# A change to a kernel

A Trainium2 kernel in Tile for eight cores. Each change is traced through the code before it is run; then its result is given, and at the end why.

## The inputs

From the reference program:

~~~python
kernel_name = 'mk_cond_seq_d2_seqx_r4_787b85'
~~~

The reference program's inputs, by name, type and shape, before any split over the cores:

~~~text
x: bfloat16 [2, 1024, 288]
cond_1152: bfloat16 [2, 288]
L0_cond_W_qkv: bfloat16 [288, 864]
L0_cond_b_qkv: bfloat16 [864]
L0_cond_W_proj: bfloat16 [288, 288]
L0_cond_b_proj: bfloat16 [288]
L0_cond_W_fc1: bfloat16 [288, 1152]
L0_cond_b_fc1: bfloat16 [1152]
L0_cond_W_fc2: bfloat16 [1152, 288]
L0_cond_b_fc2: bfloat16 [288]
L0_cond_W_ada: bfloat16 [288, 1728]
L0_cond_b_ada: bfloat16 [1728]
L1_cond_w_adaln: bfloat16 [288, 1728]
L1_cond_b_adaln: bfloat16 [1728]
L1_cond_w_qkv: bfloat16 [288, 864]
L1_cond_b_qkv: bfloat16 [864]
L1_cond_w_proj: bfloat16 [288, 288]
L1_cond_b_proj: bfloat16 [288]
L1_cond_w_gate: bfloat16 [288, 4]
L1_cond_w1: bfloat16 [4, 288, 1152]
L1_cond_b1: bfloat16 [4, 1152]
L1_cond_w2: bfloat16 [4, 1152, 288]
L1_cond_b2: bfloat16 [4, 288]
~~~

## The kernel

This version passes the check below. Lines that stand in the diff are not repeated here, as marked.

~~~python
import concourse.bass as bass
import concourse.tile as tile
from concourse import mybir
from concourse.libnrt import PhysicalAddress, logical_to_physical_core_id
from concourse.masks import make_identity
F32 = mybir.dt.float32
F16 = mybir.dt.float16
BF16 = mybir.dt.bfloat16
ACTF = mybir.ActivationFunctionType
OP = mybir.AluOpType
AX = mybir.AxisListType
# ... lines 12 to 20 stand in the diff
    node = arm.node_id_4
    base = arm.logical % 128 - arm.logical % 8
    addr = [PhysicalAddress.from_phys(logical_to_physical_core_id(base + r, node, trn_type="TRN2"))
            for r in range(8)]
    return arm.logical % 8, addr
def kk(k):
    return 97 if k == 2 else 96
def kernel(tc, ins, outs):
    nc = tc.nc
    with tc.tile_pool(name="w", bufs=1) as W, tc.tile_pool(name="act", bufs=1) as A, \
            tc.tile_pool(name="tmp", bufs=3) as T, \
            tc.tile_pool(name="ps_s", bufs=2, space=PSUM) as PS, \
            tc.tile_pool(name="ps_o", bufs=1, space=PSUM) as PO, \
            tc.tile_pool(name="ps_m", bufs=2, space=PSUM) as PM:
        Kernel(tc, nc, ins, outs[0], W, A, T, PS, PO, PM).run()
class Kernel:
    def __init__(self, tc, nc, ins, out, W, A, T, PS, PO, PM):
# ... lines 38 to 98 stand in the diff
        for k in range(3):
            nc.tensor.matmul(ps[:, 0:288], lhsT=self.scb[0:kk(k), k, :],
                             rhs=self.ada_w[l][0:kk(k), k, j * 288:(j + 1) * 288], start=(k == 0), stop=(k == 2))
# ... lines 102 to 323 stand in the diff
            self.dma(eng, t[0:72], w.rearrange("(k p) n -> p k n", p=72))
# ... lines 325 to 344 stand in the diff
            L1["w1"], L1["w2"], L1["b2"] = [], [], []
            for e in range(4):
                L1["w1"].append(self.load_aug(nc.sync, "w1_%d" % e, ins[p1 + "w1"][e], ins[p1 + "b1"][e:e + 1], 1152))
                t = W.tile([128, 9, 288], BF16, name="w2_%d" % e)
                self.dma(nc.sync, t[:], ins[p1 + "w2"][e].rearrange("(k p) n -> p k n", p=128))
                L1["w2"].append(t)
# ... lines 351 to 455 stand in the diff
~~~

## The check

Each version is built for the chip and then run in the instruction-level simulator with its race detector on. The run must end, and the outputs must be finite and agree with the reference within bounds. A version can fail by a data race, a semaphore race, a deadlock, NaN or inf, wrong values, a read of memory that it has not written, or a refusal by the build. The simulator fills memory that was never written with NaN and refuses most reads of bytes that still belong to an earlier tile. Tile gives a tile its slot at its first write; tiles of one tag take their slots in the order in which the code first writes them, while other ready work may be reordered; a deadlock over slots is found when the kernel is built.

## Change 1, to the kernel above

~~~diff
--- before.py
+++ after.py
@@ -12,9 +12,10 @@
 PSUM = bass.MemoryType.PSUM
 SHIFT = 30.0
 QS = 18 ** -0.5
-KV_V = 1024
-KV_W = 1024 + 2 * 304
+KV_V = 512
+KV_W = 512 + 304
 GELU = ACTF.Gelu_apprx_tanh
+LOOK = 2
 def input_shard_spec():
     return {"x": ("core_a", ("core_b", "hbm"), None), "cond_1152": ("core_a", None)}
 def chip_peers(arm):
@@ -38,61 +39,82 @@
         self.tc, self.nc, self.ins, self.out = tc, nc, ins, out
         self.W, self.A, self.T, self.PS, self.PO, self.PM = W, A, T, PS, PO, PM
         self.gate_dep = None
-    def mps(self):
-        return self.PM.tile([128, 512], F32, name="ps_m", tag="m")
+        self.last_gelu = None
+    def mps(self, dt=F32, n=512):
+        return self.PM.tile([128, n], dt, name="ps_m", tag="m")
+    def order(self, later, earlier, sync=False):
+        self.tc.add_manual_dep(
+            later.ins, earlier.ins.name,
+            mybir.DependencyInfo(mybir.DependencyClass.Sync if sync else mybir.DependencyClass.NoSync,
+                                 mybir.DependencyReason.DATA), reason="order")
     def dma(self, eng, out, in_):
         d = eng.dma_start(out=out, in_=in_)
         if self.gate_dep is not None:
-            self.tc.add_manual_dep(d.ins, self.gate_dep.ins.name,
-                                   mybir.DependencyInfo(mybir.DependencyClass.Sync, mybir.DependencyReason.DATA),
-                                   reason="hold back")
+            self.order(d, self.gate_dep, sync=True)
         return d
     def load_aug(self, eng, name, w, b, n, tag=None):
         t = self.W.tile([97, 3, n], BF16, name=name, tag=tag or name)
         self.dma(eng, t[0:96, :, :], w.rearrange("(k p) n -> p k n", p=96))
         self.dma(eng, t[96:97, 2, :], b)
         return t
-    def ln(self, src, xh, n=2):
+    def load_qkv(self, l, w, b, engs):
+        self.dma(engs[0], self.qkv_w[l][0:96], w.rearrange("(k p) n -> p k n", p=96))
+        self.dma(engs[1], self.qkv_w[l][96:97, 2, 576:864], b[None, 576:864])
+        with self.nc.allow_non_contiguous_dma(reason="16 short runs per bias row"):
+            for i in range(2):
+                self.dma(engs[1], self.wqk[l][96:97, 2, i, :, :].rearrange("p q (h d) -> p (q h) d", d=32)[:, :, 0:18],
+                         b[None, 288 * i:288 * (i + 1)].rearrange("o (h d) -> o h d", d=18))
+    def clear_qk(self, l, eng):
+        w = self.wqk[l]
+        eng.memset(w[:], 0.0)
+        for i, v in enumerate((-SHIFT / QS, 1.0)):
+            eng.memset(w[96:97, 2, i, :, :].rearrange("p q (h d) -> p (q h) d", d=32)[:, :, 18:19], v)
+    def pad_qk(self, l, engs):
+        w, src = self.wqk[l], self.qkv_w[l]
+        for n, (i, q) in enumerate((i, q) for i in range(2) for q in range(4)):
+            engs[n % len(engs)].tensor_copy(
+                w[0:96, :, i, q, :].rearrange("p k (h d) -> p k h d", d=32)[:, :, :, 0:18],
+                src[0:96, :, i * 288 + q * 72:i * 288 + (q + 1) * 72].rearrange("p k (h d) -> p k h d", d=18))
+    def act_set_exp(self):
+        p = self.nc.scalar.preload_act_table_set("natural_log_exp_and_others")
+        if self.last_gelu is not None:
+            self.order(p, self.last_gelu)
+    def ln(self, src, xh):
         nc, T = self.nc, self.T
-        st = T.tile([128, n, 6], F32, name="st", tag="st")
-        mv = T.tile([128, n, 2], F32, name="mv", tag="mv")
-        rs = T.tile([128, n], F32, name="rs", tag="rs")
-        for i in range(n):
-            nc.vector.bn_stats(st[:, i, :], src[:, i, :])
-            nc.vector.bn_aggr(mv[:, i, :], st[:, i, :])
-        nc.scalar.activation(rs[:], mv[:, :, 1], ACTF.Ln, bias=self.eps[:])
+        st = T.tile([128, 6], F32, name="st", tag="st")
+        mv = T.tile([128, 2], F32, name="mv", tag="mv")
+        rs = T.tile([128, 1], F32, name="rs", tag="rs")
+        nc.vector.bn_stats(st[:], src)
+        nc.vector.bn_aggr(mv[:], st[:])
+        nc.scalar.activation(rs[:], mv[:, 1:2], ACTF.Ln, bias=self.eps[:])
         nc.scalar.activation(rs[:], rs[:], ACTF.Exp, scale=-0.5)
-        for i in range(n):
-            nc.vector.tensor_scalar(xh[:, i, :], src[:, i, :], mv[:, i, 0:1], rs[:, i:i + 1], OP.subtract, OP.mult)
+        nc.vector.tensor_scalar(xh, src, mv[:, 0:1], rs[:], OP.subtract, OP.mult)
     def transpose_mod(self, xh, hT, ss, o):
         nc = self.nc
-        ps = self.PM.tile([96, 3, 256], F16, name="ps_t", tag="m")
+        ps = self.PM.tile([96, 3, 128], F16, name="ps_t", tag="m")
         for c in range(3):
-            for t in range(2):
-                nc.tensor.transpose(ps[:, c, t * 128:(t + 1) * 128], xh[:, t, c * 96:(c + 1) * 96], self.ident[:])
+            nc.tensor.transpose(ps[:, c, :], xh[:, c * 96:(c + 1) * 96], self.ident[:])
         for c in range(3):
-            if c == 1:
-                nc.scalar.activation(hT[0:96, c, :], ps[:, c, :], ACTF.Identity,
-                                     bias=ss[:, o + c:o + c + 1], scale=ss[:, o + 3 + c:o + 4 + c])
-            else:
-                nc.vector.tensor_scalar(hT[0:96, c, :], ps[:, c, :],
-                                        ss[:, o + 3 + c:o + 4 + c], ss[:, o + c:o + c + 1], OP.mult, OP.add)
-    def ada_cols(self, l):
+            nc.vector.tensor_scalar(hT[0:96, c, :], ps[:, c, :],
+                                    ss[:, o + 3 + c:o + 4 + c], ss[:, o + c:o + c + 1], OP.mult, OP.add)
+    def new_hT(self, name):
+        t = self.A.tile([97, 3, 128], F16, name=name)
+        self.nc.gpsimd.memset(t[96:97, 2, :], 1.0)
+        return t
+    def ada_cols(self, l, o):
         nc = self.nc
         w = self.ada_w[l]
-        ss = self.W.tile([96, 12], F32, name="ss%d" % l)
-        for half, js in enumerate(((0, 1), (3, 4))):
-            ps = self.mps()
-            for jj, j in enumerate(js):
-                for c in range(3):
-                    for k in range(3):
-                        nc.tensor.matmul(ps[0:96, jj * 3 + c:jj * 3 + c + 1],
-                                         lhsT=w[0:kk(k), k, j * 288 + c * 96:j * 288 + c * 96 + 96],
-                                         rhs=self.sc[0:kk(k), k:k + 1], start=(k == 0), stop=(k == 2))
-            o = half * 6
-            nc.vector.tensor_copy(ss[:, o:o + 3], ps[0:96, 0:3])
-            nc.vector.tensor_scalar(ss[:, o + 3:o + 6], ps[0:96, 3:6], 1.0, None, OP.add)
-        return ss
+        ss = self.ss[l]
+        ps = self.mps()
+        for jj in range(2):
+            j = jj + o // 2
+            for c in range(3):
+                for k in range(3):
+                    nc.tensor.matmul(ps[0:96, jj * 3 + c:jj * 3 + c + 1],
+                                     lhsT=w[0:kk(k), k, j * 288 + c * 96:j * 288 + c * 96 + 96],
+                                     rhs=self.sc[0:kk(k), k:k + 1], start=(k == 0), stop=(k == 2))
+        nc.vector.tensor_copy(ss[:, o:o + 3], ps[0:96, 0:3])
+        nc.vector.tensor_scalar(ss[:, o + 3:o + 6], ps[0:96, 3:6], 1.0, None, OP.add)
     def ada_gate(self, l, j):
         nc = self.nc
         ps = self.mps()
@@ -102,222 +124,302 @@
         gt = self.W.tile([128, 288], F32, name="g%d_%d" % (l, j))
         nc.vector.tensor_copy(gt[:], ps[:, 0:288])
         return gt
-    def pad_qk(self, l, engs):
-        w, src = self.wqk[l], self.qkv_w[l]
+    def qkv(self, l, t, hT, act_help):
+        nc = self.nc
+        own = self.kv[l][t][0]
+        psk = self.mps()
         for q in range(4):
-            for i in range(2):
-                engs[q].tensor_copy(
-                    w[:, :, i, q, :].rearrange("p k (h d) -> p k h d", d=32)[:, :, :, 0:18],
-                    src[:, :, i * 288 + q * 72:i * 288 + (q + 1) * 72].rearrange("p k (h d) -> p k h d", d=18))
-    def q_quad(self, l, q, hT):
-        nc = self.nc
-        ps = self.mps()
+            for k in range(3):
+                nc.tensor.matmul(psk[:, q * 128:(q + 1) * 128], lhsT=self.wqk[l][0:kk(k), k, 1, q, :],
+                                 rhs=hT[0:kk(k), k, :], start=(k == 0 and q == 0), stop=(k == 2),
+                                 skip_group_check=True)
+        nc.vector.tensor_copy(own[:, 0:512], psk[:])
+        yield
+        psv = self.mps()
         for k in range(3):
-            nc.tensor.matmul(ps[:, 0:256], lhsT=self.wqk[l][0:kk(k), k, 0, q, :], rhs=hT[0:kk(k), k, :],
+            nc.tensor.matmul(psv[:, 0:288], lhsT=hT[0:kk(k), k, :], rhs=self.qkv_w[l][0:kk(k), k, 576:864],
                              start=(k == 0), stop=(k == 2))
+        nc.vector.tensor_copy(own[:, KV_V:].rearrange("p (h d) -> p h d", d=19)[:, :, 0:18],
+                              psv[:, 0:288].rearrange("p (h d) -> p h d", d=18))
+        yield
+        psq = self.mps()
+        for q in range(4):
+            for k in range(3):
+                nc.tensor.matmul(psq[:, q * 128:(q + 1) * 128], lhsT=self.wqk[l][0:kk(k), k, 0, q, :],
+                                 rhs=hT[0:kk(k), k, :], start=(k == 0 and q == 0), stop=(k == 2),
+                                 skip_group_check=True)
         for j in range(4):
             r = slice(32 * j, 32 * j + 32)
-            if j % 2:
-                nc.scalar.copy(self.qm[r, q, j, :], ps[r, 0:256])
+            dst, src = self.qm[t][r, :, j, :], psq[r, :].rearrange("p (q n) -> p q n", n=128)
+            if j % 2 and act_help:
+                nc.scalar.copy(dst, src)
             else:
-                nc.vector.tensor_copy(self.qm[r, q, j, :], ps[r, 0:256])
-    def k_quad(self, l, q, hT, kv):
-        nc = self.nc
-        ps = self.mps()
-        for k in range(3):
-            nc.tensor.matmul(ps[:, 0:256], lhsT=self.wqk[l][0:kk(k), k, 1, q, :], rhs=hT[0:kk(k), k, :],
-                             start=(k == 0), stop=(k == 2))
-        nc.vector.tensor_copy(kv[:, q * 256:(q + 1) * 256], ps[:, 0:256])
-    def v_tile(self, l, t, hT, kv):
-        nc = self.nc
-        ps = self.mps()
-        for k in range(3):
-            nc.tensor.matmul(ps[:, 0:288], lhsT=hT[0:kk(k), k, t * 128:(t + 1) * 128],
-                             rhs=self.qkv_w[l][0:kk(k), k, 576:864], start=(k == 0), stop=(k == 2))
-        dst = kv[:, KV_V + t * 304:KV_V + (t + 1) * 304].rearrange("p (h d) -> p h d", d=19)[:, :, 0:18]
-        nc.vector.tensor_copy(dst, ps[:, 0:288].rearrange("p (h d) -> p h d", d=18))
-    def S(self, u):
-        nc = self.nc
-        b, q, pr = self.units[u]
-        kv = self.kv[b]
-        sp = self.PS.tile([128, 2, 512], F32, name="s_ps", tag="s")
-        for t in range(2):
-            for hh in range(2):
-                nc.tensor.matmul(sp[:, hh, t * 256:(t + 1) * 256],
-                                 lhsT=kv[:, q * 256 + t * 128:q * 256 + (t + 1) * 128],
-                                 rhs=self.qm[:, q, 2 * pr + hh, :], start=True, stop=True)
-        pt = self.T.tile([128, 2, 512], BF16, name="pt", tag="pt")
-        nc.scalar.activation(pt[:], sp[:], ACTF.Exp, bias=self.nshift[:], scale=QS)
-        self.pts[u] = pt
-    def PV(self, u):
-        nc = self.nc
-        b, q, pr = self.units[u]
-        kv, pt = self.kv[b], self.pts.pop(u)
-        last = None
-        for hh in range(2):
-            h = 4 * q + 2 * pr + hh
-            half, hl = h // 8, h % 8
-            for t in range(2):
-                for qt in range(2):
-                    last = nc.tensor.matmul(
-                        self.o_ps[half][:, qt, hl * 19:(hl + 1) * 19],
-                        lhsT=pt[:, hh, t * 256 + qt * 128:t * 256 + (qt + 1) * 128],
-                        rhs=kv[:, KV_V + t * 304 + h * 19:KV_V + t * 304 + (h + 1) * 19],
-                        start=(b == 0 and hl == 0 and t == 0 and qt == 0), stop=(b == 3 and t == 1),
-                        skip_group_check=True)
-        return last
-    def normalize(self, half, osb):
-        nc = self.nc
-        ov = self.o_ps[half][:].rearrange("p t (h d) -> p t h d", d=19)
-        rec = self.T.tile([128, 2, 8], F32, name="rec", tag="rec")
-        nc.vector.reciprocal(rec[:], ov[:, :, :, 18])
-        for qt in range(2):
-            nc.vector.tensor_tensor(osb[:, qt, half * 144:(half + 1) * 144].rearrange("p (h d) -> p h d", d=18),
-                                    ov[:, qt, :, 0:18], rec[:, qt, :, None].to_broadcast([128, 8, 18]), OP.mult)
-    def o_transpose(self, half, osb, oT):
-        nc = self.nc
-        ps = self.PM.tile([72, 2, 256], F16, name="ps_t", tag="m")
-        for i in range(2):
-            c = 2 * half + i
-            for t in range(2):
-                nc.tensor.transpose(ps[:, i, t * 128:(t + 1) * 128], osb[:, t, c * 72:(c + 1) * 72], self.ident[:])
-        nc.vector.tensor_copy(oT[0:72, 2 * half:2 * half + 2, :], ps[:])
-    def attention(self, l, hT, hooks):
-        tc, nc = self.tc, self.nc
-        self.units = [(b, q, pr) for b in range(4) for q in range(4) for pr in range(2)]
-        self.pts = {}
-        self.kv = [self.A.tile([128, KV_W], F16, name="kv%d_%d" % (l, j)) for j in range(4)]
-        own = self.kv[0]
-        nc.gpsimd.memset(own[:, KV_V:], 1.0)
-        self.o_ps = [self.PO.tile([128, 2, 152], F32, name="o_ps%d" % h, tag="o%d" % h) for h in range(2)]
-        osb = self.T.tile([128, 2, 288], F16, name="osb", tag="osb")
-        oT = self.oT
-        self.q_quad(l, 0, hT)
-        self.k_quad(l, 0, hT, own)
-        self.S(0)
-        self.S(1)
-        self.v_tile(l, 0, hT, own)
-        self.v_tile(l, 1, hT, own)
-        for q in range(1, 4):
-            self.q_quad(l, q, hT)
-            self.k_quad(l, q, hT, own)
-            self.PV(2 * q - 2)
-            self.S(2 * q)
-            self.PV(2 * q - 1)
-            self.S(2 * q + 1)
-        with tc.collective(replica_groups=[list(range(8))], shared_outs=[t[:] for t in self.kv[1:]], sems=4) as cc:
+                nc.vector.tensor_copy(dst, src)
+        yield
+    def exchange(self, l, ts):
+        tc = self.tc
+        recv = [self.kv[l][t][j] for j in range(1, 4) for t in ts]
+        with tc.collective(replica_groups=[list(range(8))], shared_outs=[t[:] for t in recv], sems=4) as cc:
             passed = cc.remote_sem_update_broadcast(cc.sems[3]).ins
             for arm in tc.SwitchCoreId([mybir.EngineType.Pool], n=512):
                 r, addr = chip_peers(arm)
                 for j in range(1, 4):
                     pa = addr[r - r % 4 + (r - j) % 4]
-                    cc.remote_dma(self.kv[j][:], own[:], remote_sem=cc.sems[j - 1], pid=pa.pnc, routing_id=pa.rid,
-                                  dma_engine_mask=0xffff)
+                    for t in ts:
+                        cc.remote_dma(self.kv[l][t][j][:], self.kv[l][t][0][:], remote_sem=cc.sems[j - 1],
+                                      pid=pa.pnc, routing_id=pa.rid, dma_engine_mask=0xffff)
             for j in range(1, 4):
-                cc.wait_inc(cc.sems[j - 1], 16, acquire=[self.kv[j][:]])
-            cc.wait_inc(cc.sems[3], passed.remote_sem_inc(), acquire=[self.kv[3][:]])
-        for u in range(6, 32):
-            if u + 2 < 32:
-                self.S(u + 2) if u + 2 >= 8 else None
-            last = self.PV(u)
-            if u in hooks:
-                hooks[u](last)
-            if u == 27:
-                self.normalize(0, osb)
-            if u == 29:
-                self.o_transpose(0, osb, oT)
-        self.normalize(1, osb)
-        self.o_transpose(1, osb, oT)
-    def attn_out(self, wp, xres, xo):
-        nc = self.nc
-        for t in range(2):
-            ps = self.mps()
-            for c in range(4):
-                n = 73 if c == 3 else 72
-                nc.tensor.matmul(ps[:, 0:288], lhsT=self.oT[0:n, c, t * 128:(t + 1) * 128], rhs=wp[0:n, c, :],
-                                 start=(c == 0), stop=(c == 3))
-            nc.vector.tensor_tensor(xo[:, t, :], ps[:, 0:288], xres[:, t, :], OP.add)
-    def hidden(self, w1, hT):
-        nc = self.nc
-        hm = self.T.tile([128, 9, 256], F16, name="hm", tag="hm")
-        for c3 in range(3):
-            ps = self.PS.tile([128, 3, 256], F32, name="s_ps", tag="s")
-            for i in range(3):
-                c = c3 * 3 + i
-                for k in range(3):
-                    nc.tensor.matmul(ps[:, i, :], lhsT=w1[0:kk(k), k, c * 128:(c + 1) * 128],
-                                     rhs=hT[0:kk(k), k, :], start=(k == 0), stop=(k == 2))
-            nc.scalar.activation(hm[:, c3 * 3:c3 * 3 + 3, :], ps[:], GELU)
-        return hm
-    def mlp_out(self, w2, b2, hm, t):
-        nc = self.nc
+                cc.wait_inc(cc.sems[j - 1], 16 * len(ts), acquire=[self.kv[l][t][j][:] for t in ts])
+            cc.wait_inc(cc.sems[3], passed.remote_sem_inc(), acquire=[self.kv[l][ts[-1]][3][:]])
+    def S(self, u):
+        nc = self.nc
+        l, qt, q, keys = self.units[u]
+        sp = self.PS.tile([128, 2, 512], F32, name="s_ps", tag="s")
+        for i, (j, kt) in enumerate(keys):
+            nc.tensor.matmul(sp[:, i, :], lhsT=self.kv[l][kt][j][:, q * 128:(q + 1) * 128],
+                             rhs=self.qm[qt][:, q, :, :].rearrange("p j n -> p (j n)"), start=True, stop=True)
+        pt = self.T.tile([128, 2, 512], BF16, name="pt", tag="pt", bufs=4)
+        nc.scalar.activation(pt[:], sp[:], ACTF.Exp, scale=QS)
+        self.pts[u] = pt
+    def PV(self, u):
+        nc = self.nc
+        l, qt, q, keys = self.units[u]
+        pt = self.pts.pop(u)
+        n = self.seen.get((l, qt), 0)
+        if n == 0:
+            self.o_ps[l, qt] = self.PO.tile([128, 512], F32, name="o_ps%d" % qt, tag="o%d" % qt)
+        o = self.o_ps[l, qt]
+        last = None
+        for jh in range(4):
+            h = 4 * q + jh
+            for i, (j, kt) in enumerate(keys):
+                last = nc.tensor.matmul(
+                    o[:, h * 19:(h + 1) * 19], lhsT=pt[:, i, jh * 128:(jh + 1) * 128],
+                    rhs=self.kv[l][kt][j][:, KV_V + h * 19:KV_V + (h + 1) * 19],
+                    start=(n == 0 and jh == 0 and i == 0), stop=(n >= 12 and i == 1), skip_group_check=True)
+        self.seen[l, qt] = n + 1
+        return last
+    def attn_out(self, l, t, xres, xo, wp):
+        nc = self.nc
+        ov = self.o_ps[l, t][:, 0:304].rearrange("p (h d) -> p h d", d=19)
+        rec = self.T.tile([128, 16], F32, name="rec", tag="rec")
+        osb = self.T.tile([128, 288], F16, name="osb", tag="osb")
+        nc.vector.reciprocal(rec[:], ov[:, :, 18])
+        nc.vector.tensor_tensor(osb[:].rearrange("p (h d) -> p h d", d=18), ov[:, :, 0:18],
+                                rec[:, :, None].to_broadcast([128, 16, 18]), OP.mult)
+        yield
+        oT = self.oT[l][t]
+        ps = self.PM.tile([72, 4, 128], F16, name="ps_t", tag="m")
+        for c in range(4):
+            nc.tensor.transpose(ps[:, c, :], osb[:, c * 72:(c + 1) * 72], self.ident[:])
+        nc.vector.tensor_copy(oT[0:72, :, :], ps[:])
+        yield
         ps = self.mps()
+        for c in range(4):
+            n = 73 if c == 3 else 72
+            nc.tensor.matmul(ps[:, 0:288], lhsT=oT[0:n, c, :], rhs=wp()[0:n, c, :], start=(c == 0), stop=(c == 3))
+        nc.vector.tensor_tensor(xo[:], ps[:, 0:288], xres, OP.add)
+        yield
+    def norm_T(self, src, hT, ss, o):
+        xh = self.T.tile([128, 288], F16, name="xh", tag="xh")
+        self.ln(src, xh[:])
+        yield
+        self.transpose_mod(xh[:], hT, ss, o)
+        yield
+    def fc1_group(self, ps, w1, chunks, hT):
+        nc = self.nc
+        for i, c in enumerate(chunks):
+            for k in range(3):
+                nc.tensor.matmul(ps[:, i * 128:(i + 1) * 128], lhsT=w1[0:kk(k), k, c * 128:(c + 1) * 128],
+                                 rhs=hT[0:kk(k), k, :], start=(k == 0 and i % 4 == 0), stop=(k == 2),
+                                 skip_group_check=True)
+    def fc2(self, w2, b2, hm, ps):
+        nc = self.nc
         nc.tensor.matmul(ps[:, 0:288], lhsT=self.ones[:], rhs=b2[:], start=True, stop=False)
         for c in range(9):
-            nc.tensor.matmul(ps[:, 0:288], lhsT=hm[:, c, t * 128:(t + 1) * 128], rhs=w2[:, c, :],
-                             start=False, stop=(c == 8))
-        return ps
+            nc.tensor.matmul(ps[:, 0:288], lhsT=hm[:, c, :], rhs=w2[:, c, :], start=False, stop=(c == 8))
+    def chain0(self, t):
+        nc, A, T = self.nc, self.A, self.T
+        x2 = A.tile([128, 288], F32, name="x2_%d" % t)
+        yield from self.attn_out(0, t, self.xt[:, t, :], x2, lambda: self.G["wp0"])
+        h2T = self.new_hT("h2T0_%d" % t)
+        yield from self.norm_T(x2[:], h2T, self.ss[0], 6)
+        hm = T.tile([128, 9, 128], F16, name="hm", tag="hm")
+        for g in range(3):
+            ps = self.mps()
+            self.fc1_group(ps, self.fc1, range(3 * g, 3 * g + 3), h2T)
+            self.last_gelu = nc.scalar.activation(hm[:, 3 * g:3 * g + 3, :],
+                                                  ps[:, 0:384].rearrange("p (c n) -> p c n", n=128), GELU)
+            yield
+        self.act_set_exp()
+        ps = self.mps()
+        self.fc2(self.w2g, self.b2g, hm, ps)
+        x3 = A.tile([128, 288], F32, name="x3_%d" % t)
+        nc.vector.tensor_tensor(x3[:], ps[:, 0:288], x2[:], OP.add)
+        self.x3[t] = x3
+        yield
+        hT = self.new_hT("hT1_%d" % t)
+        yield from self.norm_T(x3[:], hT, self.ss[1], 0)
+        yield from self.qkv(1, t, hT, t == 1)
+        self.exchange(1, [t])
+    def gating(self, hT):
+        nc, T = self.nc, self.T
+        lg = T.tile([128, 4], F32, name="lg", tag="lg")
+        ps = self.mps()
+        for k in range(3):
+            nc.tensor.matmul(ps[:, 0:4], lhsT=hT[0:96, k, :], rhs=self.L1["gate"][:, k, :],
+                             start=(k == 0), stop=(k == 2))
+        nc.vector.tensor_copy(lg[:], ps[:, 0:4])
+        cnt = T.tile([128, 4], F32, name="cnt", tag="cnt")
+        cmp = T.tile([128, 4, 4], F32, name="cmp", tag="cmp")
+        for j in range(4):
+            lj = lg[:, j:j + 1]
+            if j > 0:
+                nc.vector.tensor_tensor(cmp[:, j, 0:j], lj.to_broadcast([128, j]), lg[:, 0:j], OP.is_gt)
+            nc.vector.tensor_tensor(cmp[:, j, j:4], lj.to_broadcast([128, 4 - j]), lg[:, j:4], OP.is_ge)
+        nc.vector.tensor_reduce(cnt[:], cmp[:].rearrange("p j e -> p e j"), AX.X, OP.add)
+        sel = T.tile([128, 4], F32, name="sel", tag="sel")
+        nc.vector.tensor_scalar(sel[:], cnt[:], 2.5, None, OP.is_lt)
+        sl = T.tile([128, 4], F32, name="sl", tag="sl")
+        nc.vector.tensor_tensor(sl[:], sel[:], lg[:], OP.mult)
+        sm = T.tile([128, 1], F32, name="sm", tag="sm")
+        nc.vector.tensor_reduce(sm[:], sl[:], AX.X, OP.add)
+        d = T.tile([128, 4], F32, name="d", tag="d")
+        nc.vector.tensor_scalar(d[:], lg[:], 2.0, sm[:], OP.mult, OP.subtract)
+        nc.scalar.activation(d[:], d[:], ACTF.Tanh, scale=0.5)
+        nc.vector.tensor_scalar(d[:], d[:], 0.5, 0.5, OP.mult, OP.add)
+        cw = T.tile([128, 4], F32, name="cw", tag="cw")
+        nc.vector.tensor_tensor(cw[:], d[:], sel[:], OP.mult)
+        return cw
+    def chain1(self, t, tail):
+        nc, A, T, L1 = self.nc, self.A, self.T, self.L1
+        x4 = A.tile([128, 288], F32, name="x4_%d" % t)
+        yield from self.attn_out(1, t, self.x3[t][:], x4, lambda: self.G["wp1"])
+        h2T = self.new_hT("h2T1_%d" % t)
+        yield from self.norm_T(x4[:], h2T, self.ss[1], 6)
+        hm = T.tile([128, 36, 128], F16, name="hmall", tag="hmall", bufs=2)
+        acc = A.tile([128, 288], F32, name="acc%d" % t)
+        cw = None
+        def out_expert(e):
+            ps = self.mps()
+            self.fc2(L1["w2"][e], L1["b2"][e], hm[:, 9 * e:9 * e + 9, :], ps)
+            if e == 0:
+                nc.vector.tensor_scalar(acc[:], ps[:, 0:288], cw[:, 0:1], None, OP.mult)
+            else:
+                nc.vector.scalar_tensor_tensor(acc[:], ps[:, 0:288], cw[:, e:e + 1], acc[:], OP.mult, OP.add)
+        def group(ps, g, n):
+            for i in range(n):
+                c = g * n + i
+                if c < 36:
+                    self.fc1_group(ps[:, i * 128:(i + 1) * 128], L1["w1"][c // 9], [c % 9], h2T) if False else None
+            flat = [g * n + i for i in range(n) if g * n + i < 36]
+            for i, c in enumerate(flat):
+                for k in range(3):
+                    nc.tensor.matmul(ps[:, i * 128:(i + 1) * 128],
+                                     lhsT=L1["w1"][c // 9][0:kk(k), k, (c % 9) * 128:(c % 9 + 1) * 128],
+                                     rhs=h2T[0:kk(k), k, :], start=(k == 0 and i % 4 == 0), stop=(k == 2),
+                                     skip_group_check=True)
+            return flat
+        if tail:
+            done = 0
+            for g in range(5):
+                ps = self.PS.tile([128, 1024], F32, name="s_ps", tag="s")
+                flat = group(ps, g, 8)
+                self.last_gelu = nc.scalar.activation(
+                    hm[:, flat[0]:flat[-1] + 1, :],
+                    ps[:, 0:128 * len(flat)].rearrange("p (c n) -> p c n", n=128), GELU)
+                if g == 0:
+                    cw = self.gating(h2T)
+                if g >= 2:
+                    out_expert(g - 2)
+                yield
+            out_expert(3)
+        else:
+            cw = self.gating(h2T)
+            hp = T.tile([128, 36, 128], F16, name="hpre", tag="hpre", bufs=1)
+            for g in range(9):
+                ps = self.mps()
+                flat = group(ps, g, 4)
+                nc.vector.tensor_copy(hp[:, 4 * g:4 * g + 4, :], ps[:].rearrange("p (c n) -> p c n", n=128))
+                yield
+            for e in range(4):
+                self.last_gelu = nc.scalar.activation(hm[:, 9 * e:9 * e + 9, :], hp[:, 9 * e:9 * e + 9, :], GELU)
+            self.act_set_exp()
+            yield
+            for e in range(4):
+                out_expert(e)
+                yield
+        fin = A.tile([128, 288], BF16, name="fin%d" % t)
+        nc.vector.tensor_tensor(acc[:], acc[:], self.G["g1"][:], OP.mult)
+        nc.vector.tensor_tensor(fin[:], acc[:], x4[:], OP.add)
+        fall = A.tile([128, 8, 288], BF16, name="fall%d" % t)
+        with self.tc.collective(replica_groups=[list(range(8))], shared_outs=[fall[:]], sems=1) as cc:
+            inc = cc.remote_dma_broadcast_einops(fall[:], fin[:], remote_sem=cc.sems[0], repeat="R p f -> S p R f")
+            cc.wait_inc(cc.sems[0], inc, acquire=[fall[:]])
+        of = self.out.rearrange("b (r t p) c -> p (b r) t c", t=2, p=128)
+        nc.sync.dma_start(out=of[:, :, t, :], in_=fall[:])
+        yield
     def b2_rows(self, name):
         t = self.W.tile([128, 288], BF16, name=name)
         self.nc.gpsimd.memset(t[:], 0.0)
         return t
     def run(self):
         tc, nc, ins, W, A, T = self.tc, self.nc, self.ins, self.W, self.A, self.T
-        nc.scalar.preload_act_table_set("natural_log_exp_and_others")
+        self.act_set_exp()
         p0, p1 = "L0_cond_", "L1_cond_"
         c_col = W.tile([96, 3], BF16, name="c_col")
+        xt = self.xt = A.tile([128, 2, 288], BF16, name="xt")
+        nc.sync.dma_start(out=xt[:], in_=ins["x"][0].rearrange("(t p) c -> p t c", p=128))
         with nc.allow_non_contiguous_dma(reason="tiny"):
-            nc.scalar.dma_start(out=c_col[:], in_=ins["cond_1152"][0].rearrange("(k p) -> p k", p=96))
-        xt = A.tile([128, 2, 288], BF16, name="xt")
-        nc.sync.dma_start(out=xt[:], in_=ins["x"][0].rearrange("(t p) c -> p t c", p=128))
-        self.ada_w = [W.tile([97, 3, 1728], BF16, name="ada%d" % l, tag="ada") for l in range(1)]
-        ada0 = self.ada_w[0]
+            nc.gpsimd.dma_start(out=c_col[:], in_=ins["cond_1152"][0].rearrange("(k p) -> p k", p=96))
+        ada0 = W.tile([97, 3, 1728], BF16, name="ada0")
+        self.ada_w = [ada0]
         wa = ins[p0 + "W_ada"].rearrange("(k p) n -> p k n", p=96)
         nc.sync.dma_start(out=ada0[0:96, :, 0:576], in_=wa[:, :, 0:576])
         nc.scalar.dma_start(out=ada0[96:97, 2, :], in_=ins[p0 + "b_ada"][None, :])
         self.qkv_w = [W.tile([97, 3, 864], BF16, name="qkv%d" % l) for l in range(2)]
         self.wqk = [W.tile([97, 3, 2, 4, 128], BF16, name="wqk%d" % l) for l in range(2)]
-        for l in range(2):
-            nc.gpsimd.memset(self.qkv_w[l][96:97, :, :], 0.0)
-        wq = ins[p0 + "W_qkv"].rearrange("(k p) n -> p k n", p=96)
-        nc.sync.dma_start(out=self.qkv_w[0][0:96], in_=wq)
-        nc.scalar.dma_start(out=self.qkv_w[0][96:97, 2, :], in_=ins[p0 + "b_qkv"][None, :])
+        self.ss = [W.tile([96, 12], F32, name="ss%d" % l) for l in range(2)]
+        ident_f = W.tile([128, 128], F32, name="ident_f")
+        make_identity(nc, ident_f[:])
+        self.clear_qk(0, nc.vector)
+        self.load_qkv(0, ins[p0 + "W_qkv"], ins[p0 + "b_qkv"], [nc.sync, nc.scalar])
         nc.sync.dma_start(out=ada0[0:96, :, 576:1728], in_=wa[:, :, 576:1728])
         self.eps = W.tile([128, 1], F32, name="eps")
         nc.vector.memset(self.eps[:], 1e-6)
-        self.nshift = W.tile([128, 1], F32, name="nshift")
-        nc.vector.memset(self.nshift[:], -SHIFT)
-        ident_f = W.tile([128, 128], F32, name="ident_f")
-        make_identity(nc, ident_f[:])
+        self.sc = W.tile([97, 3], F16, name="sc")
+        nc.vector.memset(self.sc[:], 1.0)
+        self.qm = [A.tile([128, 4, 4, 128], F16, name="qm%d" % t) for t in range(2)]
+        for t in range(2):
+            nc.vector.memset(self.qm[t][:], 0.0)
         self.ident = W.tile([128, 128], F16, name="ident")
         nc.vector.tensor_copy(self.ident[:], ident_f[:])
-        self.sc = W.tile([97, 3], F16, name="sc")
-        nc.vector.memset(self.sc[:], 1.0)
-        nc.gpsimd.memset(self.wqk[0][:], 0.0)
-        self.qm = A.tile([128, 4, 4, 256], F16, name="qm")
-        nc.gpsimd.memset(self.qm[:], 0.0)
-        hT = A.tile([97, 3, 256], F16, name="hT")
-        h2T = A.tile([97, 3, 256], F16, name="h2T")
-        self.oT = A.tile([73, 4, 256], F16, name="oT")
-        nc.vector.memset(hT[96:97, 2, :], 1.0)
-        nc.gpsimd.memset(h2T[96:97, 2, :], 1.0)
-        nc.gpsimd.memset(self.oT[:], 1.0)
+        self.kv = [[[A.tile([128, KV_W], F16, name="kv%d_%d_%d" % (l, t, j)) for j in range(4)]
+                    for t in range(2)] for l in range(2)]
+        hT = [self.new_hT("hT0_%d" % t) for t in range(2)]
+        for l in range(2):
+            for t in range(2):
+                nc.gpsimd.memset(self.kv[l][t][0][:, KV_V:], 1.0)
+        self.oT = [[A.tile([73, 4, 128], F16, name="oT%d_%d" % (l, t)) for t in range(2)] for l in range(2)]
+        for l in range(2):
+            for t in range(2):
+                nc.gpsimd.memset(self.oT[l][t][:], 1.0)
         self.ones = W.tile([128, 128], F16, name="ones")
         nc.gpsimd.memset(self.ones[:], 1.0)
-        nc.gpsimd.memset(self.wqk[1][:], 0.0)
         ex = W.tile([96, 3], F32, name="ex")
         nc.scalar.activation(ex[:], c_col[:], ACTF.Exp, scale=-1.0)
         nc.vector.tensor_scalar(ex[:], ex[:], 1.0, None, OP.add)
         nc.vector.reciprocal(ex[:], ex[:])
         nc.vector.tensor_tensor(self.sc[0:96, :], ex[:], c_col[:], OP.mult)
         self.scb = W.tile([97, 3, 128], F16, name="scb")
-        xh = T.tile([128, 2, 288], F16, name="xh", tag="xh")
-        self.ln(xt, xh)
-        self.pad_qk(0, [nc.vector, nc.gpsimd, nc.gpsimd, nc.gpsimd])
-        ss0 = self.ada_cols(0) if False else None
-        ss0 = self.ada_cols(0)
-        self.transpose_mod(xh, hT, ss0, 0)
         nc.gpsimd.tensor_copy(self.scb[:], self.sc[:, :, None].to_broadcast([97, 3, 128]))
+        xh = [T.tile([128, 288], F16, name="xh", tag="xh") for t in range(2)]
+        for t in range(2):
+            self.ln(xt[:, t, :], xh[t][:])
+        self.ada_cols(0, 0)
+        self.pad_qk(0, [nc.vector])
+        for t in range(2):
+            self.transpose_mod(xh[t][:], hT[t], self.ss[0], 0)
         def load_proj(eng, l, w, b):
             t = W.tile([73, 4, 288], BF16, name="proj%d" % l)
             nc.gpsimd.memset(t[:], 0.0)
@@ -325,20 +427,29 @@
             self.dma(eng, t[72:73, 3, :], b)
             return t
         proj = [load_proj(nc.sync, 0, ins[p0 + "W_proj"], ins[p0 + "b_proj"][None, :])]
-        fc1 = self.load_aug(nc.sync, "fc1", ins[p0 + "W_fc1"], ins[p0 + "b_fc1"][None, :], 1152)
+        self.fc1 = self.load_aug(nc.sync, "fc1", ins[p0 + "W_fc1"], ins[p0 + "b_fc1"][None, :], 1152)
         fc2 = W.tile([128, 9, 288], BF16, name="fc2")
         self.dma(nc.sync, fc2[:], ins[p0 + "W_fc2"].rearrange("(k p) n -> p k n", p=128))
         b2_0 = self.b2_rows("b2_0")
         self.dma(nc.sync, b2_0[0:1, :], ins[p0 + "b_fc2"][None, :])
-        L1 = {}
+        L1 = self.L1 = {}
+        G = self.G = {}
+        self.x3 = [None, None]
+        self.w2g = W.tile([128, 9, 288], F16, name="w2g")
+        self.b2g = W.tile([128, 288], F16, name="b2g")
+        def fold_gate(l, g):
+            wp = W.tile([73, 4, 288], F16, name="wp%d" % l)
+            for c in range(4):
+                nc.gpsimd.tensor_tensor(wp[:, c, :], proj[l][:, c, :], g[0:73, :], OP.mult)
+            return wp
         def hook_load(last):
             self.gate_dep = last
-            w = W.tile([97, 3, 1728], BF16, name="ada1", tag="ada")
+            w = W.tile([97, 3, 1728], BF16, name="ada1")
             self.dma(nc.sync, w[0:96], ins[p1 + "w_adaln"].rearrange("(k p) n -> p k n", p=96))
             self.dma(nc.sync, w[96:97, 2, :], ins[p1 + "b_adaln"][None, :])
             self.ada_w.append(w)
-            self.dma(nc.sync, self.qkv_w[1][0:96], ins[p1 + "w_qkv"].rearrange("(k p) n -> p k n", p=96))
-            self.dma(nc.sync, self.qkv_w[1][96:97, 2, :], ins[p1 + "b_qkv"][None, :])
+            self.clear_qk(1, nc.gpsimd)
+            self.load_qkv(1, ins[p1 + "w_qkv"], ins[p1 + "b_qkv"], [nc.sync, nc.sync])
             proj.append(load_proj(nc.sync, 1, ins[p1 + "w_proj"], ins[p1 + "b_proj"][None, :]))
             L1["gate"] = W.tile([96, 3, 4], BF16, name="wgate")
             self.dma(nc.sync, L1["gate"][:], ins[p1 + "w_gate"].rearrange("(k p) n -> p k n", p=96))
@@ -351,105 +462,69 @@
                 b2 = self.b2_rows("b2_1_%d" % e)
                 self.dma(nc.sync, b2[0:1, :], ins[p1 + "b2"][e:e + 1])
                 L1["b2"].append(b2)
-        def fold_gate(l, g):
-            wp = W.tile([73, 4, 288], F16, name="wp%d" % l)
-            for c in range(4):
-                nc.gpsimd.tensor_tensor(wp[:, c, :], proj[l][:, c, :], g[0:73, :], OP.mult)
-            return wp
-        w2g = W.tile([128, 9, 288], F16, name="w2g")
-        b2g = W.tile([128, 288], F16, name="b2g")
-        G = {}
         def hook_gates0(last):
-            g = self.ada_gate(0, 2)
-            G["wp0"] = fold_gate(0, g)
+            self.ada_cols(0, 6)
+            G["wp0"] = fold_gate(0, self.ada_gate(0, 2))
             g = self.ada_gate(0, 5)
-            nc.gpsimd.tensor_tensor(b2g[:], b2_0[:], g[:], OP.mult)
+            nc.gpsimd.tensor_tensor(self.b2g[:], b2_0[:], g[:], OP.mult)
             for c in range(9):
-                nc.gpsimd.tensor_tensor(w2g[:, c, :], fc2[:, c, :], g[:], OP.mult)
+                nc.gpsimd.tensor_tensor(self.w2g[:, c, :], fc2[:, c, :], g[:], OP.mult)
         def hook_ada1(last):
-            G["ss1"] = self.ada_cols(1)
+            self.ada_cols(1, 0)
+            self.ada_cols(1, 6)
             G["wp1"] = fold_gate(1, self.ada_gate(1, 2))
             G["g1"] = self.ada_gate(1, 5)
-            self.pad_qk(1, [nc.gpsimd] * 4)
-        self.attention(0, hT, {8: hook_gates0, 10: hook_load, 22: hook_ada1})
-        self.gate_dep = None
-        x1 = A.tile([128, 2, 288], F32, name="x1")
-        self.attn_out(G["wp0"], xt, x1)
-        xh = T.tile([128, 2, 288], F16, name="xh", tag="xh")
-        self.ln(x1, xh)
-        nc.scalar.preload_act_table(GELU)
-        self.transpose_mod(xh, h2T, ss0, 6)
-        hm = self.hidden(fc1, h2T)
-        nc.scalar.preload_act_table_set("natural_log_exp_and_others")
-        x2 = A.tile([128, 2, 288], F32, name="x2")
-        for t in range(2):
-            ps = self.mlp_out(w2g, b2g, hm, t)
-            nc.vector.tensor_tensor(x2[:, t, :], ps[:, 0:288], x1[:, t, :], OP.add)
-        xh = T.tile([128, 2, 288], F16, name="xh", tag="xh")
-        self.ln(x2, xh)
-        self.transpose_mod(xh, hT, G["ss1"], 0)
-        self.attention(1, hT, {})
-        x3 = A.tile([128, 2, 288], F32, name="x3")
-        self.attn_out(G["wp1"], x2, x3)
-        xh = T.tile([128, 2, 288], F16, name="xh", tag="xh")
-        self.ln(x3, xh)
-        nc.scalar.preload_act_table(GELU)
-        self.transpose_mod(xh, h2T, G["ss1"], 6)
-        hms = [self.hidden(L1["w1"][0], h2T)]
-        cw = self.gating(L1["gate"], h2T)
-        acc = A.tile([128, 2, 288], F32, name="acc")
-        fin = A.tile([128, 2, 288], BF16, name="fin")
-        for e in range(4):
-            if e < 3:
-                hms.append(self.hidden(L1["w1"][e + 1], h2T))
-            for t in range(2):
-                ps = self.mlp_out(L1["w2"][e], L1["b2"][e], hms[e], t)
-                if e == 0:
-                    nc.vector.tensor_scalar(acc[:, t, :], ps[:, 0:288], cw[:, t, e:e + 1], None, OP.mult)
-                else:
-                    nc.vector.scalar_tensor_tensor(acc[:, t, :], ps[:, 0:288], cw[:, t, e:e + 1], acc[:, t, :],
-                                                   OP.mult, OP.add)
-        for t in range(2):
-            nc.vector.tensor_tensor(acc[:, t, :], acc[:, t, :], G["g1"][:], OP.mult)
-            nc.vector.tensor_tensor(fin[:, t, :], acc[:, t, :], x3[:, t, :], OP.add)
-        of = self.out.rearrange("b (r t p) c -> p (b r) t c", t=2, p=128)
-        fall = [A.tile([128, 8, 288], BF16, name="fall%d" % t) for t in range(2)]
-        with tc.collective(replica_groups=[list(range(8))], shared_outs=[f[:] for f in fall], sems=2) as cc:
-            for t in range(2):
-                inc = cc.remote_dma_broadcast_einops(fall[t][:], fin[:, t, :], remote_sem=cc.sems[t],
-                                                     repeat="R p f -> S p R f")
-                cc.wait_inc(cc.sems[t], inc, acquire=[fall[t][:]])
-        for t in range(2):
-            nc.sync.dma_start(out=of[:, :, t, :], in_=fall[t][:])
-    def gating(self, wg, hT):
-        nc, T = self.nc, self.T
-        lg = T.tile([128, 2, 4], F32, name="lg", tag="lg")
-        ps = self.mps()
-        for t in range(2):
-            for k in range(3):
-                nc.tensor.matmul(ps[:, t * 4:(t + 1) * 4], lhsT=hT[0:96, k, t * 128:(t + 1) * 128], rhs=wg[:, k, :],
-                                 start=(k == 0), stop=(k == 2))
-        nc.vector.tensor_copy(lg[:], ps[:, 0:8].rearrange("p (t e) -> p t e", e=4))
-        cnt = T.tile([128, 2, 4], F32, name="cnt", tag="cnt")
-        cmp = T.tile([128, 2, 4], F32, name="cmp", tag="cmp")
-        nc.vector.memset(cnt[:], 0.0)
-        for j in range(4):
-            lj = lg[:, :, j:j + 1]
-            if j > 0:
-                nc.vector.tensor_tensor(cmp[:, :, 0:j], lj.to_broadcast([128, 2, j]), lg[:, :, 0:j], OP.is_gt)
-            nc.vector.tensor_tensor(cmp[:, :, j:4], lj.to_broadcast([128, 2, 4 - j]), lg[:, :, j:4], OP.is_ge)
-            nc.vector.tensor_tensor(cnt[:], cnt[:], cmp[:], OP.add)
-        sel = T.tile([128, 2, 4], F32, name="sel", tag="sel")
-        nc.vector.tensor_scalar(sel[:], cnt[:], 3.5, None, OP.is_lt)
-        nc.vector.scalar_tensor_tensor(sel[:], cnt[:], 2.5, sel[:], OP.is_lt, OP.mult)
-        sl = T.tile([128, 2, 4], F32, name="sl", tag="sl")
-        nc.vector.tensor_tensor(sl[:], sel[:], lg[:], OP.mult)
-        sm = T.tile([128, 2], F32, name="sm", tag="sm")
-        nc.vector.tensor_reduce(sm[:], sl[:], AX.X, OP.add)
-        d = T.tile([128, 2, 4], F32, name="d", tag="d")
-        nc.vector.scalar_tensor_tensor(d[:], lg[:], 2.0, sm[:, :, None].to_broadcast([128, 2, 4]), OP.mult, OP.subtract)
-        nc.scalar.activation(d[:], d[:], ACTF.Tanh, scale=0.5)
-        nc.vector.tensor_scalar(d[:], d[:], 0.5, 0.5, OP.mult, OP.add)
-        cw = self.A.tile([128, 2, 4], F32, name="cw")
-        nc.vector.tensor_tensor(cw[:], d[:], sel[:], OP.mult)
-        return cw
+            self.pad_qk(1, [nc.gpsimd])
+        U = self.units = []
+        quads = range(4)
+        own0 = [(0, 0), (0, 1)]
+        U += [(0, 0, q, own0) for q in quads] + [(0, 1, q, own0) for q in quads]
+        for qt in range(2):
+            U += [(0, qt, q, [(j, 0), (j, 1)]) for j in range(1, 4) for q in quads]
+        A0, A1 = [(0, 0), (1, 0)], [(2, 0), (3, 0)]
+        B0, B1 = [(0, 1), (1, 1)], [(2, 1), (3, 1)]
+        U += [(1, 0, q, ks) for ks in (A0, A1) for q in quads]
+        U += [(1, 1, q, A0) for q in quads]
+        U += [(1, 0, q, ks) for ks in (B0, B1) for q in quads]
+        U += [(1, 1, q, ks) for ks in (A1, B0, B1) for q in quads]
+        self.pts, self.seen, self.o_ps = {}, {}, {}
+        N = len(U)
+        hooks = {3: hook_load, 5: hook_gates0, 14: hook_ada1}
+        c00, c01 = self.chain0(0), self.chain0(1)
+        c10, c11 = self.chain1(0, False), self.chain1(1, True)
+        plan = [(c00, 19, 2), (c01, 31, 2), (c10, 51, 2)]
+        must = {31: [c00], 39: [c01]}
+        for _ in self.qkv(0, 0, hT[0], True):
+            pass
+        g1 = self.qkv(0, 1, hT[1], True)
+        next(g1)
+        next(g1)
+        self.S(0)
+        self.S(1)
+        next(g1)
+        self.exchange(0, [0, 1])
+        for u in range(N):
+            for c in must.get(u, ()):
+                for _ in c:
+                    pass
+            last = self.PV(u)
+            if u + 2 < N and u not in (30, 31, 38, 39):
+                self.S(u + 2)
+            if u in (31, 39):
+                pass
+            if u in hooks:
+                hooks[u](last)
+            for c, first, rate in plan:
+                if u >= first:
+                    for _ in range(rate):
+                        if next(c, 1) is not None:
+                            break
+            if u == 31:
+                self.S(32)
+                self.S(33)
+            if u == 39:
+                self.S(40)
+                self.S(41)
+        for c in (c10, c11):
+            for _ in c:
+                pass
~~~

### Trace

1. Hunks in order.
 - Constants: `KV_V` 1024→512, `KV_W` 1632→816; `LOOK` is added.
 - Helpers: `order`, `load_qkv`, `clear_qk`, `pad_qk`, `act_set_exp`, per-tile `ln`, `transpose_mod`, `new_hT`, and `ada_cols`, now one half per call.
 - `qkv` replaces the quad functions. `exchange` works on `kv[l][t][j]` with sems 0 to 3.
 - `S`, `PV`, `attn_out` work on a 128-query tile, with tags `s`, `pt` (bufs=4), `o0`, `o1`, `m`.
 - `chain0`, `chain1`, `gating`: new tags `hm`, `hmall` (bufs=2), `hpre` (bufs=1), plus per-tile `x2`, `x3`, `x4`, `acc`, `fin`, `fall`.
 - `run`: `ada0` and `ada1` lose their shared tag. A unit list and a plan drive the generators.

2. PSUM. `s_ps` is 2×512×4 = 4096 bytes, two banks, times 2 = 4. `o0` and `o1` take one bank each. `m` takes one bank, times 2. The sum is 8 of 8 banks, and the tail's `[128, 1024]` F32 also has 4096 bytes.

3. PV flags. `start=(n == 0 and jh == 0 and i == 0)` fires once per `(l, qt)`, at q=0, h=0. The Trainium skill's page on PSUM says that this clears the bits of the bank, so the later head columns overwrite first and then add. For (0,0) the units are 0–3 and 8–19, 16 in all, and `n >= 12` marks the last four. (1,0) has 32–39 and 44–51, also 16. `qkv` uses `k == 0 and q == 0` in the same way over disjoint columns.

4. Shift column. Is the constant safe in BF16? `-SHIFT / QS` is about -127.28 and rounds to -127.5. It multiplies a key column of 1.0, so every logit shifts by the same 30.05, and normalization cancels that. Row 96 is cleared by `eng.memset(w[:], 0.0)` and then takes the bias by DMA in shape [1,16,18] against [1,16,18]. `pad_qk` writes rows 0:96 only, and V reads columns 576:864 of row 96, which the second DMA loads.

5. Plan. `c00` starts at u=19, just after PV(19), the last unit of (0,0). It yields 3+2+3+1+2+3 = 14 times, two per unit, so u=19..25 covers them and u=26 runs `exchange(1, [0])`. S(32) is held until after u=31. `c01` starts at 31, yields through u=37 and exchanges at 38. S(40), of tile 1, is held until 39 is past. `ss[1]` is written by the hook at 14 and `G["wp0"]` by the hook at 5, both before use. `c10` starts at 51, the last unit of (1,0). N is 8+24+32 = 64, and no key is missing.

6. Exchange. With `ts=[0,1]` two DMAs of 16 land on each `sems[j-1]`, and the wait is `16 * len(ts)` = 32, the full count of both. With one tile it is 16. The receive tiles have distinct names per layer, tile and peer, so no receive slot is reused. No fault shows here.

7. SBUF must be summed, as `ada1` no longer shares `ada0`'s slot and `hmall` and `hpre` are large. W pool, bytes per partition:
 - ada 2×10368 = 20736; qkv 2×5184 = 10368; wqk 2×6144 = 12288.
 - proj 2×2304 = 4608; wp 4608; fc1 6912; fc2 5184; w2g 5184; b2_0 and b2g 1152.
 - w1 4×6912 = 27648; w2 4×5184 = 20736; b2_1 4×576 = 2304; gates 4×1152 = 4608.
 - ident_f 512, ident 256, scb 768, ones 256, ss and small ones about 300.
 The sum is about 128,430.

8. A pool: xt 1152; qm 2×4096 = 8192; kv 16×1632 = 26112; eight hT tiles of 768 = 6144; oT 4×1024 = 4096; x2, x3, x4 and acc 8×1152 = 9216; fin 1152; fall 2×4608 = 9216. The sum is 65,280.

9. T pool, bufs=3 unless stated: pt 4×2048 = 8192; xh 1728; osb 1728; hm 3×2304 = 6912; hmall 2×36×128×2 = 18432; hpre 9216; st, mv, rs, rec and the gating tiles about 1,340. The sum is about 47,550.

10. The total is 128,430 + 65,280 + 47,550 = about 241,260 bytes. The Trainium skill's page on SBUF gives 224 KiB active per partition, 229,376 bytes, and about 208 KiB usable, 212,992 bytes. The excess is about 28 KB over the usable figure and about 12 KB over the physical one.

11. Does the same count contradict the passing version? There W has one ada slot, about 118,070. A has kv 8×3264, qm 8192, hT and h2T 3072, oT 2048, x1–x3 6912, acc 2304, fin 1152, fall 9216 and xt 1152, about 60,160. T has xh 3456, pt 6144, osb 3456, hm 3×4608 = 13824 and small ones, about 28,400. That is about 206,630, below 212,992. The method agrees with a pass there, and the old `tag="ada"` sharing fits a tight budget.

12. Could slots be shared over time instead? All pools are opened in one `with` in `kernel` and stay open through `run()`. A tag holds `bufs` slots sized to its largest tile, and without `offset=` only tiles of one tag share. The large tiles carry distinct names: `w1_0` to `w1_3`, `w2_0` to `w2_3`, the 16 `kv` tiles, `ada0`, `ada1`. Nothing is closed before `hmall` and `hpre` need space. The excess stands.

13. Remaining places, briefly. `self.fc1_group(...) if False else None` never calls. `cmp` in `gating` is fully written per j: 0:j and j:4. `gate_dep` is no longer reset, but every later `self.dma` call lies in `hook_load`. GpSimd operands are all in SBUF. The gate folding reads `ada_gate` results copied to W.

14. Weighing: the flags, the plan and the exchange counts close. The SBUF demand exceeds the partition by a margin that padding or a missed small tile cannot undo, whatever the schedule, and it is met when the build places the pools. The forecast is a refusal for lack of space.

Verdict before the run: the build refuses it (chance of passing: 6 in 100).

### Result

The version was refused by the build.

~~~text
ValueError: Not enough space for pool "tmp" with 46.4375 kb per partition, max_allocated=0 in MemoryType.SB. There was 18.6875 kb per partition left
Pool allocated at kernel.py:42
~~~

## Trying a fix

Step 10 found this fault. Pool "tmp" is the trace's T: 46.4375 kb is 47,552 bytes, against step 9's 47,550. W and A leave 18.6875 kb, 19,136 bytes. The shortfall is 28,416 bytes, to be met from lifetimes that do not overlap.

~~~diff
--- before.py
+++ after.py
@@ -241,9 +241,9 @@
     def chain0(self, t):
         nc, A, T = self.nc, self.A, self.T
-        x2 = A.tile([128, 288], F32, name="x2_%d" % t)
+        x2 = A.tile([128, 288], F32, name="x2_%d" % t, tag="x2_%d" % t)
         yield from self.attn_out(0, t, self.xt[:, t, :], x2, lambda: self.G["wp0"])
         h2T = self.new_hT("h2T0_%d" % t)
         yield from self.norm_T(x2[:], h2T, self.ss[0], 6)
-        hm = T.tile([128, 9, 128], F16, name="hm", tag="hm")
+        hm = T.tile([128, 9, 128], F16, name="hm", tag="hm", bufs=2)
         for g in range(3):
             ps = self.mps()
@@ -294,5 +294,5 @@
     def chain1(self, t, tail):
         nc, A, T, L1 = self.nc, self.A, self.T, self.L1
-        x4 = A.tile([128, 288], F32, name="x4_%d" % t)
+        x4 = A.tile([128, 288], F32, name="x4_%d" % t, tag="x2_%d" % t)
         yield from self.attn_out(1, t, self.x3[t][:], x4, lambda: self.G["wp1"])
         h2T = self.new_hT("h2T1_%d" % t)
@@ -337,12 +337,11 @@
         else:
             cw = self.gating(h2T)
-            hp = T.tile([128, 36, 128], F16, name="hpre", tag="hpre", bufs=1)
             for g in range(9):
                 ps = self.mps()
                 flat = group(ps, g, 4)
-                nc.vector.tensor_copy(hp[:, 4 * g:4 * g + 4, :], ps[:].rearrange("p (c n) -> p c n", n=128))
+                nc.vector.tensor_copy(hm[:, 4 * g:4 * g + 4, :], ps[:].rearrange("p (c n) -> p c n", n=128))
                 yield
             for e in range(4):
-                self.last_gelu = nc.scalar.activation(hm[:, 9 * e:9 * e + 9, :], hp[:, 9 * e:9 * e + 9, :], GELU)
+                self.last_gelu = nc.scalar.activation(hm[:, 9 * e:9 * e + 9, :], hm[:, 9 * e:9 * e + 9, :], GELU)
             self.act_set_exp()
             yield
@@ -373,5 +372,5 @@
         with nc.allow_non_contiguous_dma(reason="tiny"):
             nc.gpsimd.dma_start(out=c_col[:], in_=ins["cond_1152"][0].rearrange("(k p) -> p k", p=96))
-        ada0 = W.tile([97, 3, 1728], BF16, name="ada0")
+        ada0 = W.tile([97, 3, 1728], BF16, name="ada0", tag="ada")
         self.ada_w = [ada0]
         wa = ins[p0 + "W_ada"].rearrange("(k p) n -> p k n", p=96)
@@ -422,5 +421,5 @@
             self.transpose_mod(xh[t][:], hT[t], self.ss[0], 0)
         def load_proj(eng, l, w, b):
-            t = W.tile([73, 4, 288], BF16, name="proj%d" % l)
+            t = W.tile([73, 4, 288], BF16, name="proj%d" % l, tag="proj")
             nc.gpsimd.memset(t[:], 0.0)
             self.dma(eng, t[0:72], w.rearrange("(k p) n -> p k n", p=72))
@@ -429,5 +428,5 @@
         proj = [load_proj(nc.sync, 0, ins[p0 + "W_proj"], ins[p0 + "b_proj"][None, :])]
         self.fc1 = self.load_aug(nc.sync, "fc1", ins[p0 + "W_fc1"], ins[p0 + "b_fc1"][None, :], 1152)
-        fc2 = W.tile([128, 9, 288], BF16, name="fc2")
+        fc2 = W.tile([128, 9, 288], BF16, name="fc2", tag="fc2")
         self.dma(nc.sync, fc2[:], ins[p0 + "W_fc2"].rearrange("(k p) n -> p k n", p=128))
         b2_0 = self.b2_rows("b2_0")
@@ -445,5 +444,5 @@
         def hook_load(last):
             self.gate_dep = last
-            w = W.tile([97, 3, 1728], BF16, name="ada1")
+            w = W.tile([97, 3, 1728], BF16, name="ada1", tag="ada")
             self.dma(nc.sync, w[0:96], ins[p1 + "w_adaln"].rearrange("(k p) n -> p k n", p=96))
             self.dma(nc.sync, w[96:97, 2, :], ins[p1 + "b_adaln"][None, :])
@@ -457,5 +456,5 @@
             for e in range(4):
                 L1["w1"].append(self.load_aug(nc.sync, "w1_%d" % e, ins[p1 + "w1"][e], ins[p1 + "b1"][e:e + 1], 1152))
-                t = W.tile([128, 9, 288], BF16, name="w2_%d" % e)
+                t = W.tile([128, 9, 288], BF16, name="w2_%d" % e, tag="w2_%d" % e if e else "fc2")
                 self.dma(nc.sync, t[:], ins[p1 + "w2"][e].rearrange("(k p) n -> p k n", p=128))
                 L1["w2"].append(t)
@@ -490,5 +489,5 @@
         self.pts, self.seen, self.o_ps = {}, {}, {}
         N = len(U)
-        hooks = {3: hook_load, 5: hook_gates0, 14: hook_ada1}
+        hooks = {3: hook_gates0, 5: hook_load, 14: hook_ada1}
         c00, c01 = self.chain0(0), self.chain0(1)
         c10, c11 = self.chain1(0, False), self.chain1(1, True)
~~~

Sharing saves 10,368 for `ada`, 5,184 for `fc2`, 2,304 for `proj` and 2,304 for `x4`; `hpre` gives 9,216 and the third `hm` 2,304. That is 31,680 bytes, 3,264 beyond the shortfall. Running `hook_gates0` before `hook_load` puts the old tiles' last reads before the new first writes, so no slot deadlock should arise. GELU in place is elementwise. The remaining risk is a second fault in the exchange or the values that the refusal hid. Chance of passing: 77 in 100.

The patched version passed the check.

The run confirms that the patched version fits and passes in the simulator (it was not run on a chip). The patch cures the fault. It gives up the earlier start of the layer-1 loads, `hook_load` moving from 3 to 5, and the loads into `ada`, `fc2` and `proj` wait for their slots' last reads. No hunk ran alone. By the sum, any one of the `x4` sharing, the `proj` sharing and the `hm` cut, each worth 2,304 bytes, could be left out, with 960 bytes to spare.

## Why change 1 failed

Without `offset=`, every tag holds its own `bufs` slots for as long as its pool is open, and tiles of different tags share none; that is how Tile lays out a pool. The size of the partition comes from the Trainium skill's page on SBUF. Before the change, the shared `ada` slot and the absence of `hmall` and `hpre` kept the total within it.

On a chip. The build refuses this version, so no program exists and nothing reaches a chip.

The trace in hindsight. Steps 7 to 10 decided it, and step 12 rightly found no sharing in the version as written. The patch created it, with shared tags and with GELU in place.

One small misfigure: step 11's "about 28,400" for the old `T` pool recounts to 28,128 (26,880 for the large tiles, 1,248 for the small ones), so its total is nearer 206,400; the comparison holds. Step 1 also lists `hm` among the new tags, but `hidden` in the first kernel already used `tag="hm"`; nothing in the forecast rests on that.

The counts in steps 2, 3, 5 and 6 agree with the code on recount. In the patched version `hook_gates0`, which step 5 places at 5, runs at 3, still before `c00`. The refused build ran none of it. Apart from the order of those hooks, the patched version kept the flags, the plan and the exchange, and passed, which supports them in the simulator. The trace named no second fault.

To carry over. When a rewrite drops a shared tag, adds tiles under new tags, or enlarges tiles or their `bufs` in pools that stay open together, add bytes per partition times bufs over all tags and compare with the usable partition size.
